# A change to a kernel

A Trainium2 kernel in raw Bass. Each change is traced through the code before it is run; then its result is given, and at the end why.

## The inputs

From the reference program:

~~~python
kernel_name = 'mk_flamingo_gated_d2_seqx_r4_9e2513'
~~~

The reference program's inputs, by name, type and shape:

~~~text
x: float32 [8, 256, 256]
ctx_1024: float32 [8, 120, 256]
mask_SxS2_fk0: float32 [256, 120]
g_xattn: float32 [2]
g_ffn: float32 [2]
L0_xattn_Wq: float32 [256, 256]
L0_xattn_Wkv: float32 [512, 256]
L0_xattn_Wout: float32 [256, 256]
L0_ffn_W_fc: float32 [1024, 256]
L0_ffn_b_fc: float32 [1024]
L0_ffn_A_fc: float32 [16, 256]
L0_ffn_B_fc: float32 [1024, 16]
L0_ffn_W_proj: float32 [256, 1024]
L0_ffn_b_proj: float32 [256]
L0_ffn_A_proj: float32 [16, 1024]
L0_ffn_B_proj: float32 [256, 16]
L1_xattn_Wq: float32 [256, 256]
L1_xattn_Wkv: float32 [256, 512]
L1_ffn_gate_query: float32 [16, 256]
L1_ffn_log_temp: float32 []
L1_ffn_w1: float32 [16, 256, 1024]
L1_ffn_b1: float32 [16, 1024]
L1_ffn_w2: float32 [16, 1024, 256]
L1_ffn_b2: float32 [16, 256]
~~~

## The kernel

This version passes the check below. Parts that the changes do not touch are left out, as marked.

~~~python
from contextlib import ExitStack
import concourse.bass as bass
from concourse import mybir
F32 = mybir.dt.float32
BF16 = mybir.dt.bfloat16
I32 = mybir.dt.int32
ALU = mybir.AluOpType
ACT = mybir.ActivationFunctionType
AX = mybir.AxisListType
P = 128
EPS = 1e-5
ROUND = 12582912.0
class Sig:
    def __init__(self, sem, per=0):
        self.sem, self.per, self.n = sem, per, 0
    def up(self, ins):
        self.n += 1
# ... lines 18 to 25 stand in the diff
    FF = w_fc.shape[0]
    E, _, DFF = w1.shape
    R = a_fc.shape[0]
    CAP = 64
    NT, KT, FT = S // P, D // P, FF // P
    T = B * NT
    EF = DFF // P
    ISQ = 1.0 / 16.0
    SINK = 6
    assert B * E == P and D == 256 and FF == DFF == 1024
    with ExitStack() as cx:
        def sb(name, shape, dt=F32):
            return cx.enter_context(nc.sbuf_tensor(name, shape, dt))
        def sem(name):
            return cx.enter_context(nc.semaphore(name))
        ident = sb("ident", [P, P])
# ... lines 42 to 45 left out
        identb = sb("identb", [P, P], BF16)
# ... lines 47 to 57 left out
        xs = sb("xs", [P, T, D])
        gates4 = sb("gates4", [P, 4])
        xh = sb("xh", [P, T, D], BF16)
        xl = sb("xl", [P, T, D], BF16)
        tlog = sb("tlog", [P, NT, B, E])
        b1T = sb("b1T", [P, EF, E])
        ARENA = 41984
        arena = sb("arena", [P, ARENA])
        at = [0]
        def carve(shape, dt=F32):
            n = 1
            for s in shape:
                n *= s
            words = n if dt != BF16 else (n + 1) // 2
            v = arena[:, at[0]:at[0] + words]
            at[0] += words
            assert at[0] <= ARENA, at[0]
            if dt != F32:
                v = v.bitcast(dt)
            names = "abcdef"[:len(shape)]
            if len(shape) == 1:
                return v
            return v.rearrange(f"p ({' '.join(names)}) -> p {' '.join(names)}",
                               **{c: s for c, s in zip(names, shape)})
        ctxn = carve([B, D])
        maskr = carve([NT, C])
        wnat = carve([2 + 4 + 2, D])
        wfn = carve([FT, D])
        wpn_at = at[0]
        wpn = carve([KT, FF])
        wq1s = carve([KT, D])
        wkv1s = carve([KT, 2 * D])
        afc = carve([D])
        apj = carve([FF])
        bfn = carve([FT, R])
        bpn = carve([KT, R])
# ... lines 94 to 108 stand in the diff
        bpb = carve([D])
        ltb = carve([1])
        wmx = carve([2])
# ... lines 112 to 157 stand in the diff
        kbd_ready = sig("kbd_ready", 2)
        q_mm, q_ready = sig("q_mm", 1), sig("q_ready", 1)
        s_mm, s_masked, s_max, s_sub, s_exp = (sig(n, 8) for n in ("s_mm", "s_masked", "s_max", "s_sub", "s_exp"))
# ... lines 161 to 174 stand in the diff
        stored = sem("stored")
        ld_w1, ld_w2, ld_b2 = sig("ld_w1", 16), sig("ld_w2", 16), sig("ld_b2", 16)
# ... lines 177 to 180 left out
        m2_mm, y_t, yh_ready, yl_ready = sig("m2_mm", 2), sig("y_t", 2), sig("yh_ready", 2), sig("yl_ready", 2)
        yg_ready = sig("yg_ready", 8)
# ... lines 183 to 190 stand in the diff
        w1h, w1l = [carve([2, KT, DFF], BF16) for _ in range(2)]
        w2h, w2l = [carve([2, EF, D], BF16) for _ in range(2)]
        xgh, xgl = [carve([2, KT, B * CAP], BF16) for _ in range(2)]
        hh, hl = [carve([EF, B * CAP], BF16) for _ in range(2)]
# ... lines 195 to 198 left out
        at[0] = 0
# ... lines 200 to 220 left out
        def _(sp):
# ... lines 222 to 249 stand in the diff
            with eng.Fori(2, B - 1) as i:
                iteration(eng, i, first=True, rest=True, tail=True, ahead=True)
            iteration(eng, B - 1, first=True, rest=True, tail=True)
# ... lines 253 to 259 stand in the diff
            for m in range(KT):
                kb = k0T[:, m, bass.ds(b * C, C)] if not isinstance(b, int) else k0T[:, m, b * C:b * C + C]
                kbd_ready.up(pool.tensor_tensor(kbd[:, m], kb.unsqueeze(1).broadcast_to([P, 8, C]),
                                                blk8[:, :].unsqueeze(2).broadcast_to([P, 8, C]), ALU.mult))
        def pool_sub(pool, b, s):
# ... lines 265 to 290 stand in the diff
        @block.gpsimd
        def _(pool):
            pool.memset(ident[:, :], 0.0).then_inc(consts_made, 1)
# ... lines 294 to 306 left out
            pool.tensor_copy(identb[:, :], ident[:, :]).then_inc(consts_made, 1)
# ... lines 308 to 311 left out
                               base=E - 1, pattern=[[E, B], [0, E]], channel_multiplier=-1).then_inc(consts_made, 1)
# ... lines 313 to 339 stand in the diff
        def at_batch(t, b):
# ... lines 341 to 354 stand in the diff
                if s == 4:
# ... lines 356 to 373 stand in the diff
                    pe_scores(pe, b, s + 2)
                if s >= 1:
                    weighted(s - 1)
            def hidden(j):
                if not rest:
                    return
                if j >= 2:
# ... lines 381 to 395 stand in the diff
                pe_transposed(pe, 1, p)
            step(1)
            if rest:
                xT_ready[1].wait(pe, p, 1)
# ... lines 400 to 408 left out
            if tail:
# ... lines 410 to 417 stand in the diff
            step(3)
# ... lines 419 to 424 left out
                pe_transposed(pe, 2, p)
# ... lines 426 to 432 stand in the diff
                pe_transposed(pe, 0, i + 1)
# ... lines 434 to 450 left out
            if first:
# ... lines 452 to 454 left out
                elif tail:
                    t_ready.wait(pe, c, 1)
# ... lines 457 to 470 left out
            if first:
# ... lines 472 to 478 stand in the diff
                s_masked.wait(pe, i, 8)
                pe_scores(pe, i + 1, 1)
        def pe_prep(pe):
            n = [0]
            def group():
                if n[0] >= 8:
                    pe.wait_ge(prep_ev, n[0] - 7)
                n[0] += 1
                return (n[0] - 1) % 8
            def done(last):
                last.then_inc(prep_mm, 1)
            def put(g, c0, src, parts):
# ... lines 491 to 503 stand in the diff
                    for j in range(4):
                        last = put(g, j * C, ctxn[0:C, 4 * bh + j, k * P:k * P + P], C)
                    done(last)
            pe.wait_ge(ld_misc, 16 * N_MISC)
# ... lines 508 to 514 left out
            pe.wait_ge(prep_ev, 8)
            for m in range(KT):
                for half in range(2):
                    g = group()
                    for k in range(KT):
# ... lines 520 to 525 stand in the diff
                    for k in range(KT):
# ... lines 527 to 536 left out
            pe.wait_ge(ld_ffn, 16 * N_FFN)
# ... lines 538 to 542 left out
            g = group()
# ... lines 544 to 578 stand in the diff
            kbd_ready.wait(pe, 0, 2)
# ... lines 580 to 585 stand in the diff
                dve.wait_ge(prep_mm, n[0] + 1)
# ... lines 587 to 593 stand in the diff
            for k in range(KT):
                for bh in range(2):
# ... lines 596 to 650 stand in the diff
                s.up(dve.bn_stats(st[:, n, :], tiles(xs, b)[:, n, :]))
            s.wait(dve, b, 2)
            dve.memset(scratch[:, :], 0.0)
            for n in range(NT):
                s.up(dve.bn_aggr(mv[:, n, :], st[:, n, :]))
# ... lines 656 to 666 stand in the diff
                s_exp.wait(dve, b, s - 1)
            elif not (isinstance(b, int) and b == 0):
                s_exp.wait(dve, b - 1, 7 + s)
# ... lines 670 to 674 left out
        def dve_iteration(dve, i, first=False, rest=False, tail=False, ahead=False):
            b, p, c = i, i - 1, i - 2
            xb, xp = tiles(xs, b) if first else None, tiles(xs, p) if rest else None
# ... lines 678 to 680 left out
            def normalise(n):
# ... lines 682 to 685 left out
                att_ready.up(dve.reciprocal(rden[:, :], o[:, :, A]))
# ... lines 687 to 711 stand in the diff
                                                   scalar=gates4[:, 2:3], in1=xp, op0=ALU.mult, op1=ALU.add))
# ... lines 713 to 716 left out
            mask_max(6)
# ... lines 718 to 726 stand in the diff
                m1_ready.up(dve.tensor_reduce(nm1[:, :], bank(7)[:, 0:NT * C].rearrange("p (n c) -> p n c", n=NT),
# ... lines 728 to 744 left out
            if first:
                wo_mm.wait(dve, b, 1)
# ... lines 747 to 752 stand in the diff
            if first:
                x_attn0.wait(dve, b, 1)
# ... lines 755 to 780 stand in the diff
            def transposed(s):
                if not first:
                    return
# ... lines 784 to 790 stand in the diff
            def gelus(fs):
                if not rest:
                    return
# ... lines 794 to 801 stand in the diff
                act_xT(act, 1, p)
# ... lines 803 to 806 left out
            if tail:
# ... lines 808 to 816 stand in the diff
            transposed(4)
# ... lines 818 to 823 left out
            if rest:
                q1_mm.wait(act, p, 1)
# ... lines 826 to 829 left out
            if rest:
                m1_ready.wait(act, p, 2)
                for n in range(NT):
                    e1_ready.up(act.activation(E1[:, n, :], bank(7)[:, n * C:n * C + C], ACT.Exp,
                                               bias=nm1[:, n:n + 1], scale=ISQ, accum_out=sm1[:, n:n + 1]))
            if ahead:
                act_queries(act, i + 1)
            if rest:
                p1T_mm.wait(act, p, 1)
                p1T_ready.up(act.activation(PT1[0:C, :, :],
# ... lines 840 to 846 stand in the diff
        def _(act):
# ... lines 848 to 854 stand in the diff
            run(act, act_iteration)
# ... lines 856 to 858 left out
        def _(dve):
# ... lines 860 to 862 left out
            def step(ins):
                route_dve.n += 1
                ins.then_inc(route_dve.sem, 1)
                dve.wait_ge(route_dve.sem, route_dve.n)
            def bc(v, k=E):
                return v.unsqueeze(2).broadcast_to([P, NT * B, k])
            dve.wait_ge(t_ready.sem, B)
# ... lines 870 to 915 left out
        def _(act):
            act.wait_ge(route_dve.sem, 2)
            act.activation(ex.rearrange("p n j -> p (n j)"), tn.rearrange("p n j -> p (n j)"), ACT.Exp).then_inc(route_act, 1)
            act.wait_ge(route_dve.sem, 3)
            act.activation(ls[:, :], ls[:, :], ACT.Ln).then_inc(route_act, 1)
            act.wait_ge(route_dve.sem, 6)
            act.activation(KA[:, :], bank(0)[:, 0:S], ACT.Exp, bias=rm[:, 1:2], accum_out=rm[:, 2:3]).then_inc(route_act, 1)
            act.wait_ge(route_pe, 2)
            act.activation(KB.rearrange("p n j -> p (n j)"), bank(3)[:, 0:S], ACT.Copy).then_inc(route_act, 1)
            act.wait_ge(route_pe, 3 + 2 * (SINK - 2))
            act.activation(lnU[:, :], bank(4)[:, 0:S], ACT.Ln).then_inc(route_act, 1)
            act.wait_ge(route_dve.sem, 26)
            act.activation(aff[:, :], t6[:, :], ACT.Exp, bias=rm[:, 1:2], accum_out=rm[:, 4:5]).then_inc(route_act, 1)
        @block.tensor
        def _(pe):
            pe.wait_ge(route_dve.sem, 4)
# ... lines 932 to 938 left out
            for it in range(SINK - 2):
                pe.wait_ge(route_dve.sem, 8 + 4 * it)
# ... lines 941 to 945 left out
                pe.wait_ge(route_dve.sem, 9 + 4 * it)
# ... lines 947 to 949 left out
            pe.wait_ge(route_dve.sem, 25)
            pe.matmul(bank(4)[:, 0:S], blkB[:, :], KA[:, :], start=True, stop=True).then_inc(route_pe, 1)
            pe.wait_ge(route_dve.sem, 48)
# ... lines 953 to 962 left out
        def _(sp):
            def load(e, par):
# ... lines 965 to 967 left out
                sp.dma_start(w1r, w1_dram[:, one(w1, e)].rearrange("p a k f -> p (a k) f")).then_inc(ld_w1.sem, 16)
# ... lines 969 to 971 left out
                sp.dma_start(w2r, w2_dram[:, one(w2, e)].rearrange("p a f d -> p (a f) d")).then_inc(ld_w2.sem, 16)
# ... lines 973 to 986 left out
        def _(pool):
# ... lines 988 to 1015 left out
        def _(pe):
# ... lines 1017 to 1048 left out
            def expert(e, par, ahead, pair=0):
# ... lines 1050 to 1053 left out
                for f in range(EF):
                    if f >= 3:
                        gelu_ready.wait(pe, e, f - 2)
                    first = True
# ... lines 1058 to 1260 left out
~~~

## The check

Each version is built for the chip and then run in the instruction-level simulator with its race detector on. The run must end, and the outputs must be finite and agree with the reference within bounds. A version can fail by a data race, a semaphore race, a deadlock, NaN or inf, wrong values, a read of memory that it has not written, or a refusal by the build. The simulator fills memory that was never written with NaN and refuses most reads of bytes that still belong to an earlier tile. The race detector takes semaphore waits and drains, with what follows from them, as order. Queue order serves between TensorE's matmuls and transposes, except in the row-tile case below; on another engine it does not order a compute instruction's write after an earlier compute instruction's read, whatever the distance. It also counts as data races, when nothing orders them, two engines on one PSUM bank and 32-partition quadrant, reads included; two matmuls from different row tiles of one tiling mode into one bank and quadrant; and two Pool instructions in which different Q7 cores both read or both write the same 16 partitions, the cores being counted from each operand's start partition. A wait on an engine's compute instruction covers its earlier compute instructions. Most reads of SBUF or PSUM bytes last written under another tensor's name are refused, padding included.

## Change 1, to the kernel above

~~~diff
--- before.py
+++ after.py
@@ -18,8 +18,8 @@
         ins.then_inc(self.sem, 1)
     def wait(self, eng, b, k):
         eng.wait_ge(self.sem, b * self.per + k)
-def build(nc, x, ctx_1024, mask, g_xattn, g_ffn, wq0, wkv0, wout0, w_fc, b_fc, a_fc, bb_fc, w_proj, b_proj,
-          a_proj, bb_proj, wq1, wkv1, gate_query, log_temp, w1, b1, w2, b2, out):
+def build(nc, x, ctx_1024, mask, g_xattn, g_ffn, wq0_in, wkv0, wout0, w_fc, b_fc, a_fc, bb_fc, w_proj, b_proj,
+          a_proj, bb_proj, wq1_in, wkv1, gate_query, log_temp, w1, b1, w2, b2, out):
     B, S, D = x.shape
     C = ctx_1024.shape[1]
     H, A = 16, D // 16
@@ -94,15 +94,18 @@
         gqn = carve([D])
         bfT = carve([FF])
         bpT = carve([D])
+        raw_end = at[0]
         w0T = carve([KT, 8 * P])
-        W1T = carve([KT, FF])
-        W2T = carve([FT, D])
+        W1 = carve([2, KT, FF], BF16)
+        W2 = carve([2, FT, D], BF16)
+        wq0 = carve([2, KT, D], BF16)
+        wq1 = carve([2, KT, D], BF16)
+        gq = carve([2, KT, E], BF16)
         ctxT = carve([KT, B * C])
         k0T = carve([KT, B * C])
         k1T = carve([KT, B * C])
-        V0 = carve([B, H, A + 1])
+        V0 = carve([2, B, H, A + 1], BF16)
         V1 = carve([B, D])
-        gqT = carve([KT, E])
         bfcT = carve([FT])
         b8n = carve([P])
         b1n = carve([DFF])
@@ -112,46 +115,54 @@
         wsc = carve([4, 2])
         dense_end = at[0]
         LNS = ("attn0", "ffn0", "attn1", "ffn1")
-        def norm_buffers():
-            return carve([NT, D]), carve([KT, S]), carve([NT, 6]), carve([NT, 2]), carve([NT]), carve([NT])
+        def norm_buffers(split=True):
+            return (carve([NT, D]), carve([2, KT, S], BF16), carve([NT, 6]), carve([NT, 2]), carve([NT]), carve([NT]),
+                    carve([2, NT, D], BF16) if split else None)
         buf_a = norm_buffers()
         qT = carve([KT, S])
         kbd = wnat.rearrange("p j d -> p (j d)")[:, 0:KT * 8 * C].rearrange("p (k h c) -> p k h c", k=KT, h=8)
         Tb = carve([2, 4, C])
-        Eb = carve([2, 4, C])
         mx = carve([2, 4])
-        PT = carve([2, 4, P])
+        qTb = carve([KT, S])
         rden = carve([H])
         att = carve([NT, D])
-        hT = wfn
+        hs = wfn.rearrange("p j d -> p (j d)").bitcast(BF16).rearrange("p (i f s) -> p i f s", i=2, f=FT)
         nm1 = carve([NT])
         sm1 = carve([NT])
         ri1 = carve([NT])
         here, at[0] = at[0], wpn_at
         buf_b = norm_buffers()
-        qTb = carve([KT, S])
         assert at[0] <= wpn_at + KT * FF
+        at[0] = wpn_at + KT * FF
+        Eb = carve([2, 4, C])
+        Es = carve([2, 2, 4, C], BF16)
+        PT = carve([2, 2, 4, P], BF16)
+        attT = carve([KT, S])
+        hid = carve([4, S])
+        assert at[0] <= raw_end
         at[0] = 0
         E1 = carve([NT, C])
         PT1 = carve([NT, P])
-        buf_c = norm_buffers()
+        buf_c = norm_buffers(split=False)
         assert at[0] <= B * D
         at[0] = here
-        assert at[0] <= ARENA, at[0]
+        assert at[0] <= ARENA - 4608, at[0]
         bufs = [buf_a, buf_b, buf_b, buf_c]
         T_BANK = [0, 5, 5, 5]
         ps = cx.enter_context(nc.psum_tensor("ps", [P, 8, 512], F32))
         def bank(n, words=512):
             return ps[:, n, 0:words]
-        ld_misc, ld_w, ld_ffn, ld_x = sem("ld_misc"), sem("ld_w"), sem("ld_ffn"), sem("ld_x")
+        ld_misc, ld_ffn, ld_x = sem("ld_misc"), sem("ld_ffn"), sem("ld_x")
+        ld_w0, ld_ctx, ld_w1s = sem("ld_w0"), sem("ld_ctx"), sem("ld_w1s")
         const_ready = sem("const_ready")
         consts_made = sem("consts_made")
         absmax_ready, allmax_ready, quant_step = sem("absmax_ready"), sem("allmax_ready"), sem("quant_step")
+        fc_quantised, proj_quantised, prep_hi, wq_hi = sem("fc_quantised"), sem("proj_quantised"), sem("prep_hi"), sem("wq_hi")
         prep_mm, prep_ev = sem("prep_mm"), sem("prep_ev")
         gate_act = sem("gate_act")
         def sig(name, per):
             return Sig(sem(name), per)
-        ln_dve = [sig(f"ln_dve_{n}", 7) for n in LNS]
+        ln_dve = [sig(f"ln_dve_{n}", 9) for n in LNS]
         rstd_ready = [sig(f"rstd_{n}", 1) for n in LNS]
         xT_mm = [sig(f"xT_mm_{n}", 1) for n in LNS]
         xT_ready = [sig(f"xT_ready_{n}", 1) for n in LNS]
@@ -161,14 +172,17 @@
         pT_mm, pT_ready, av_mm = sig("pT_mm", 8), sig("pT_ready", 8), sig("av_mm", 8)
         att_ready = sig("att_ready", 4)
         attT_mm, attT_ready, wo_mm, x_attn0 = sig("attT_mm", 1), sig("attT_ready", 1), sig("wo_mm", 1), sig("x_attn0", 1)
+        es_hi, es_lo = sig("es_hi", 8), sig("es_lo", 8)
+        hf_ready = sig("hf_ready", 8)
         h_mm, h_ready, f_mm, x_ffn0 = sig("h_mm", 4), sig("h_ready", 8), sig("f_mm", 1), sig("x_ffn0", 2)
         q1_mm, q1_ready, s1_mm, m1_ready, e1_ready = (sig(n, p) for n, p in (
             ("q1_mm", 1), ("q1_ready", 1), ("s1_mm", 1), ("m1_ready", 2), ("e1_ready", 2)))
         p1T_mm, p1T_ready, av1_mm, r1_ready, x_attn1 = (sig(n, p) for n, p in (
             ("p1T_mm", 1), ("p1T_ready", 1), ("av1_mm", 1), ("r1_ready", 2), ("x_attn1", 2)))
-        xh_ready, xl_ready, g_mm, t_ready = (sig(n, 1) for n in ("xh_ready", "xl_ready", "g_mm", "t_ready"))
-        N_MISC, N_W, N_FFN, N_X = 8, 6, 6, 4
+        g_mm, t_ready = sig("g_mm", 1), sig("t_ready", 1)
+        N_MISC, N_FFN, N_X = 7, 6, 5
         CONSTS = 12
+        PREP = 36
         EV_K0 = 13
         route_dve, route_act, route_pe = Sig(sem("route_dve")), sem("route_act"), sem("route_pe")
         ROUTED = 53
@@ -183,8 +197,6 @@
         gs_ready, gst_mm = (sig(n, NT) for n in ("gs_ready", "gst_mm"))
         gt2_act, gt2_dve = (sig(n, 1) for n in ("gt2_act", "gt2_dve"))
         c_mm, out_ready = sig("c_mm", 1), sig("out_ready", 1)
-        def psb(n):
-            return ps[:, n, :].bitcast(BF16)
         at[0] = 0
         YH, YL = [carve([E // 2, B, D], BF16) for _ in range(2)]
         w1h_at = at[0]
@@ -222,28 +234,29 @@
             def ld(dst, src, s):
                 sp.dma_start(dst, src).then_inc(s, 16)
             xv = x.rearrange("b (n p) d -> p (b n) d", p=P)
-            ld(ctxn[0:C], ctx_1024.rearrange("b c d -> c b d"), ld_w)
-            ld(wnat[:, 0:2], wq0.rearrange("(j p) d -> p j d", p=P), ld_w)
-            ld(wnat[:, 2:6], wkv0.rearrange("(j p) d -> p j d", p=P), ld_w)
-            ld(wnat[:, 6:8], wout0.rearrange("(j p) d -> p j d", p=P), ld_w)
-            ld(wq1s, wq1.rearrange("(k p) n -> p k n", p=P), ld_w)
-            ld(wkv1s, wkv1.rearrange("(k p) n -> p k n", p=P), ld_w)
+            ld(wnat[:, 0:2], wq0_in.rearrange("(j p) d -> p j d", p=P), ld_w0)
+            ld(wnat[:, 2:6], wkv0.rearrange("(j p) d -> p j d", p=P), ld_w0)
+            ld(wnat[:, 6:8], wout0.rearrange("(j p) d -> p j d", p=P), ld_w0)
+            ld(ctxn[0:C], ctx_1024.rearrange("b c d -> c b d"), ld_ctx)
+            ld(wkv1s, wkv1.rearrange("(k p) n -> p k n", p=P), ld_w1s)
+            ld(wq1s, wq1_in.rearrange("(k p) n -> p k n", p=P), ld_w1s)
+            ld(gates4[:, 0:2], g_xattn.rearrange("(a d) -> a d", a=1).broadcast_to([P, 2]), ld_misc)
+            ld(gates4[:, 2:4], g_ffn.rearrange("(a d) -> a d", a=1).broadcast_to([P, 2]), ld_misc)
+            ld(ltb, log_temp.rearrange("(a d) -> a d", a=1).broadcast_to([P, 1]), ld_misc)
+            ld(gqn[0:E], gate_query, ld_misc)
+            ld(b8n[0:FT], b_fc.rearrange("(j p) -> j p", p=P), ld_misc)
+            ld(b1n[0:E], b1, ld_misc)
+            ld(bpb, b_proj.rearrange("(a d) -> a d", a=1).broadcast_to([P, D]), ld_misc)
             ld(wfn, w_fc.rearrange("(j p) d -> p j d", p=P), ld_ffn)
             ld(wpn, w_proj.rearrange("(j p) d -> p j d", p=P), ld_ffn)
             ld(bfn, bb_fc.rearrange("(j p) r -> p j r", p=P), ld_ffn)
             ld(bpn, bb_proj.rearrange("(j p) r -> p j r", p=P), ld_ffn)
             ld(afc[0:R], a_fc, ld_ffn)
             ld(apj[0:R], a_proj, ld_ffn)
-            for q in range(4):
+            ld(xs[:, 0:4, :], xv[:, 0:4, :], ld_x)
+            ld(maskr, mask.rearrange("(n p) c -> p n c", p=P), ld_x)
+            for q in range(1, 4):
                 ld(xs[:, 4 * q:4 * q + 4, :], xv[:, 4 * q:4 * q + 4, :], ld_x)
-            ld(maskr, mask.rearrange("(n p) c -> p n c", p=P), ld_misc)
-            ld(gqn[0:E], gate_query, ld_misc)
-            ld(b8n[0:FT], b_fc.rearrange("(j p) -> j p", p=P), ld_misc)
-            ld(b1n[0:E], b1, ld_misc)
-            ld(bpb, b_proj.rearrange("(a d) -> a d", a=1).broadcast_to([P, D]), ld_misc)
-            ld(ltb, log_temp.rearrange("(a d) -> a d", a=1).broadcast_to([P, 1]), ld_misc)
-            ld(gates4[:, 0:2], g_xattn.rearrange("(a d) -> a d", a=1).broadcast_to([P, 2]), ld_misc)
-            ld(gates4[:, 2:4], g_ffn.rearrange("(a d) -> a d", a=1).broadcast_to([P, 2]), ld_misc)
         def run(eng, iteration):
             iteration(eng, 0, first=True, ahead=True)
             iteration(eng, 1, first=True, rest=True, ahead=True)
@@ -253,7 +266,7 @@
             iteration(eng, B, rest=True, tail=True)
             iteration(eng, B + 1, tail=True)
         def pool_rstd(pool, L, b):
-            _, _, _, _, vpe, y0 = bufs[L]
+            vpe, y0 = bufs[L][4:6]
             ln_dve[L].wait(pool, b, 5)
             rstd_ready[L].up(pool.tensor_tensor(y0, vpe, mhalf[:, :], ALU.pow))
         def pool_keys(pool, b):
@@ -265,26 +278,47 @@
             s_max.wait(pool, b, s + 1)
             s_sub.up(pool.tensor_tensor(Tb[:, s % 2], Tb[:, s % 2],
                                         mx[:, s % 2].unsqueeze(2).broadcast_to([P, 4, C]), ALU.subtract))
+        def pool_low(pool, b, s):
+            es_hi.wait(pool, b, s + 1)
+            es_lo.up(pool.tensor_tensor(Es[:, s % 2, 1], Eb[:, s % 2], Es[:, s % 2, 0], ALU.subtract))
         def pool_iteration(pool, i, first=False, rest=False, tail=False, ahead=False):
             def sub(s):
                 if first:
                     pool_sub(pool, i, s)
+            def low(s):
+                if first:
+                    pool_low(pool, i, s)
+            def hidden(fs):
+                if rest:
+                    for f in fs:
+                        hf_ready.wait(pool, i - 1, f + 1)
+                        h_ready.up(pool.tensor_tensor(hs[:, 1, f, :], hid[:, f % 4], hs[:, 0, f, :], ALU.subtract))
             if rest:
                 pool_rstd(pool, 1, i - 1)
+            low(1)
             sub(2)
+            low(2)
             sub(3)
+            low(3)
+            hidden(range(4))
             if tail:
                 pool_rstd(pool, 3, i - 2)
             sub(4)
+            hidden(range(4, 8))
+            low(4)
             sub(5)
+            low(5)
             if rest:
                 pool_rstd(pool, 2, i - 1)
             sub(6)
+            low(6)
             sub(7)
+            low(7)
             if ahead:
                 pool_rstd(pool, 0, i + 1)
                 pool_keys(pool, i + 1)
                 pool_sub(pool, i + 1, 0)
+                pool_low(pool, i + 1, 0)
                 pool_sub(pool, i + 1, 1)
         def tiles(t, b):
             return t[:, bass.ds(b * NT, NT), :] if not isinstance(b, int) else t[:, b * NT:b * NT + NT, :]
@@ -313,27 +347,45 @@
             pool.wait_ge(consts_made, CONSTS)
             pool.wait_ge(absmax_ready, 2)
             pool.partition_all_reduce(wsc[:, 0], wmx[:, :], P, bass.bass_isa.ReduceOp.max).then_inc(allmax_ready, 1)
+            pool.wait_ge(quant_step, 2)
+            pool.tensor_scalar(wpn, wpn, wsc[:, 2, 1:2], ROUND, ALU.mult, ALU.add).then_inc(proj_quantised, 1)
+            pool.wait_ge(proj_quantised, 1)
+            pool.tensor_scalar(wpn, wpn, ROUND, 127.0, ALU.subtract, ALU.min).then_inc(proj_quantised, 1)
+            pool.wait_ge(proj_quantised, 2)
+            pool.tensor_scalar(wpn, wpn, -128.0, wsc[:, 1, 1:2], ALU.max, ALU.mult).then_inc(proj_quantised, 1)
             pool.wait_ge(prep_ev, EV_K0)
             pool_rstd(pool, 0, 0)
             pool_keys(pool, 0)
             pool_sub(pool, 0, 0)
+            pool_low(pool, 0, 0)
             pool_sub(pool, 0, 1)
             run(pool, pool_iteration)
         def transpose(pe, dst, src, parts=P):
             return pe.transpose(dst, src, ident[0:parts, 0:parts])
+        def psb(n):
+            return ps[:, n, :].bitcast(BF16)
+        def three(a, b):
+            return ((a[0], b[0]), (a[0], b[1]), (a[1], b[0]))
+        def xn_parts(L, b):
+            if L == 3:
+                return tiles(xh, b), tiles(xl, b)
+            return bufs[L][6][:, 0], bufs[L][6][:, 1]
         def pe_transposed(pe, L, b):
-            xn = bufs[L][0]
-            ln_dve[L].wait(pe, b, 7)
-            for k in range(KT):
-                for n in range(NT):
-                    last = transpose(pe, bank(T_BANK[L])[:, k * S + n * P:k * S + n * P + P],
-                                     xn[:, n, k * P:k * P + P])
+            ln_dve[L].wait(pe, b, 9)
+            for i, part in enumerate(xn_parts(L, b)):
+                for k in range(KT):
+                    for n in range(NT):
+                        c0 = (i * KT + k) * S + n * P
+                        last = pe.transpose(psb(T_BANK[L])[:, c0:c0 + P], part[:, n, k * P:k * P + P], identb[:, :])
             xT_mm[L].up(last)
-        def project(pe, to, w, wcol, xT):
+        def parts(t):
+            return t[:, 0], t[:, 1]
+        def project(pe, to, w, xT):
             for m in range(KT):
                 for k in range(KT):
-                    last = pe.matmul(bank(to)[:, m * S:m * S + S], w[:, k, wcol + m * P:wcol + m * P + P], xT[:, k, :],
-                                     start=(k == 0), stop=(k == KT - 1))
+                    for q, (wp, xp) in enumerate(three(parts(w), parts(xT))):
+                        last = pe.matmul(bank(to)[:, m * S:m * S + S], wp[:, k, m * P:m * P + P], xp[:, k, :],
+                                         start=(k == q == 0), stop=(k == KT - 1 and q == 2))
             return last
         def col(t, k, b):
             return t[:, k, bass.ds(b * C, C)] if not isinstance(b, int) else t[:, k, b * C:b * C + C]
@@ -341,14 +393,14 @@
             return t[:, bass.ds(b, 1)] if not isinstance(b, int) else t[:, b:b + 1]
         def pe_queries(pe, b):
             xT_ready[0].wait(pe, b, 1)
-            q_mm.up(project(pe, 0, w0T, 0, buf_a[1]))
+            q_mm.up(project(pe, 0, wq0, buf_a[1]))
         def pe_scores(pe, b, s):
             n, g = s // 4, s % 4
             s_mm.up(pe.matmul(bank(1 + s % 2, 4 * C), qT[:, g // 2, n * P:n * P + P],
                               kbd[:, g // 2, 4 * (g % 2):4 * (g % 2) + 4, :], start=True, stop=True))
         def pe_iteration(pe, i, first=False, rest=False, tail=False, ahead=False):
             b, p, c = i, i - 1, i - 2
-            xT, xTb, xTc = buf_a[1], buf_b[1], buf_c[1]
+            xTb, xTc = parts(buf_b[1]), parts(buf_c[1])
             def weighted(s):
                 n, g = s // 4, s % 4
                 pT_ready.wait(pe, b, s + 1)
@@ -356,18 +408,20 @@
                     att_ready.wait(pe, b, 2)
                 for h in range(4):
                     hh = 4 * g + h
-                    last = pe.matmul(bank(4)[:, hh * (A + 1):(hh + 1) * (A + 1)], PT[0:C, s % 2, h, :],
-                                     at_batch(V0, b)[0:C, :, hh, :].rearrange("p a c -> p (a c)"),
-                                     start=True, stop=True)
+                    for q, (pp, vp) in enumerate(three(parts(PT[0:C, s % 2]), parts(V0[0:C]))):
+                        last = pe.matmul(bank(4)[:, hh * (A + 1):(hh + 1) * (A + 1)], pp[:, h, :],
+                                         at_batch(vp, b)[:, :, hh, :].rearrange("p a c -> p (a c)"),
+                                         start=(q == 0), stop=(q == 2))
                 av_mm.up(last)
             def step(s):
                 if not first:
                     return
-                s_exp.wait(pe, b, s + 1)
+                es_lo.wait(pe, b, s + 1)
                 if s >= 1:
                     pT_ready.wait(pe, b, s)
-                for h in range(4):
-                    last = transpose(pe, bank(3)[0:C, h * P:h * P + P], Eb[:, s % 2, h, :])
+                for i, part in enumerate(parts(Es[:, s % 2])):
+                    for h in range(4):
+                        last = pe.transpose(psb(3)[0:C, (4 * i + h) * P:(4 * i + h + 1) * P], part[:, h, :], identb[:, :])
                 pT_mm.up(last)
                 if s + 2 < 8:
                     s_masked.wait(pe, b, s + 1)
@@ -381,15 +435,17 @@
                     h_ready.wait(pe, p, 2 * j - 2)
                 for f in (2 * j, 2 * j + 1):
                     for k in range(KT):
-                        last = pe.matmul(bank(6 + j % 2)[:, (f % 2) * S:(f % 2) * S + S],
-                                         W1T[:, k, f * P:f * P + P], xTb[:, k, :],
-                                         start=(k == 0), stop=(k == KT - 1))
+                        for q, (wp, xp) in enumerate(three(parts(W1), xTb)):
+                            last = pe.matmul(bank(6 + j % 2)[:, (f % 2) * S:(f % 2) * S + S],
+                                             wp[:, k, f * P:f * P + P], xp[:, k, :],
+                                             start=(k == q == 0), stop=(k == KT - 1 and q == 2))
                 h_mm.up(last)
             def ffn_out(n, fs):
                 for f in fs:
                     h_ready.wait(pe, p, f + 1)
-                    last = pe.matmul(bank(5)[:, n * D:n * D + D], hT[:, f, n * P:n * P + P], W2T[:, f, :],
-                                     start=(f == 0), stop=(f == FT - 1))
+                    for q, (hp, wp) in enumerate(three(parts(hs), parts(W2))):
+                        last = pe.matmul(bank(5)[:, n * D:n * D + D], hp[:, f, n * P:n * P + P], wp[:, f, :],
+                                         start=(f == q == 0), stop=(f == FT - 1 and q == 2))
                 return last
             step(0)
             if rest:
@@ -410,8 +466,9 @@
                 xT_ready[3].wait(pe, c, 1)
                 for n in range(NT):
                     for k in range(KT):
-                        last = pe.matmul(bank(0)[:, n * E:n * E + E], xTc[:, k, n * P:n * P + P], gqT[:, k, :],
-                                         start=(k == 0), stop=(k == KT - 1))
+                        for q, (xp, gp) in enumerate(three(xTc, parts(gq))):
+                            last = pe.matmul(bank(0)[:, n * E:n * E + E], xp[:, k, n * P:n * P + P], gp[:, k, :],
+                                             start=(k == q == 0), stop=(k == KT - 1 and q == 2))
                 g_mm.up(last)
             if rest:
                 ffn_out(0, range(6))
@@ -426,7 +483,7 @@
             step(6)
             if rest:
                 xT_ready[2].wait(pe, p, 1)
-                q1_mm.up(project(pe, 6, wq1s, 0, xTb))
+                q1_mm.up(project(pe, 6, wq1, buf_b[1]))
             if ahead:
                 if tail:
                     t_ready.wait(pe, c, 1)
@@ -472,7 +529,7 @@
                 attT_ready.wait(pe, b, 1)
                 for n in range(NT):
                     for k in range(KT):
-                        last = pe.matmul(bank(0)[:, n * D:n * D + D], xT[:, k, n * P:n * P + P], w0T[:, k, 6 * P:8 * P],
+                        last = pe.matmul(bank(0)[:, n * D:n * D + D], attT[:, k, n * P:n * P + P], w0T[:, k, 6 * P:8 * P],
                                          start=(k == 0), stop=(k == KT - 1))
                 wo_mm.up(last)
             if ahead:
@@ -491,13 +548,14 @@
                 w = src.shape[-1]
                 return transpose(pe, bank(g)[0:w, c0:c0 + parts], src, parts)
             pe.wait_ge(consts_made, CONSTS)
-            pe.wait_ge(ld_w, 16 * N_W)
+            pe.wait_ge(ld_w0, 16 * 3)
             for k in range(KT):
                 for jh in range(2):
                     g = group()
                     for j in range(4):
                         last = put(g, j * P, wnat[:, 4 * jh + j, k * P:k * P + P], P)
                     done(last)
+            pe.wait_ge(ld_ctx, 16)
             for k in range(KT):
                 for bh in range(2):
                     g = group()
@@ -520,6 +578,7 @@
                         last = pe.matmul(bank(g, 4 * C), w0T[:, k, D + m * P:D + m * P + P],
                                          ctxT[:, k, half * 4 * C:(half + 1) * 4 * C], start=(k == 0), stop=(k == 1))
                     done(last)
+            pe.wait_ge(ld_w1s, 16 * 2)
             for m in range(KT):
                 for half in range(2):
                     g = group()
@@ -544,35 +603,33 @@
             for j in range(KT):
                 last = put(g, j * P, bpn[:, j, :], P)
             done(last)
-            pe.wait_ge(quant_step, 8)
+            pe.wait_ge(fc_quantised, 1)
+            pe.wait_ge(prep_ev, 28)
             for k in range(KT):
                 for half in range(2):
                     g = group()
                     for j in range(4):
-                        last = put(g, j * P, wfn[:, 4 * half + j, k * P:k * P + P], P)
+                        f = 4 * half + j
+                        pe.matmul(bank(g)[:, j * P:j * P + P], wfn[:, f, k * P:k * P + P], ident[:, :],
+                                  start=True, stop=False)
+                        last = pe.matmul(bank(g)[:, j * P:j * P + P], afc[0:R, k * P:k * P + P],
+                                         bfT[0:R, f * P:f * P + P], start=False, stop=True)
                     done(last)
-            pe.wait_ge(prep_ev, 28)
-            for k in range(KT):
-                for half in range(2):
-                    g = group()
-                    done(pe.matmul(bank(g), afc[0:R, k * P:k * P + P], bfT[0:R, half * 512:half * 512 + 512],
-                                   start=True, stop=True))
+            pe.wait_ge(proj_quantised, 3)
             for q in range(4):
                 g = group()
                 for f in range(2):
+                    F = slice((2 * q + f) * P, (2 * q + f + 1) * P)
                     for j in range(KT):
-                        last = put(g, f * D + j * P, wpn[:, j, (2 * q + f) * P:(2 * q + f + 1) * P], P)
-                done(last)
-            for q in range(4):
-                g = group()
-                for f in range(2):
-                    last = pe.matmul(bank(g)[:, f * D:f * D + D], apj[0:R, (2 * q + f) * P:(2 * q + f + 1) * P],
-                                     bpT[0:R, :], start=True, stop=True)
+                        c0 = f * D + j * P
+                        pe.matmul(bank(g)[:, c0:c0 + P], wpn[:, j, F], ident[:, :], start=True, stop=False)
+                        last = pe.matmul(bank(g)[:, c0:c0 + P], apj[0:R, F], bpT[0:R, j * P:j * P + P],
+                                         start=False, stop=True)
                 done(last)
         @block.tensor
         def _(pe):
             pe_prep(pe)
-            pe.wait_ge(prep_ev, 44)
+            pe.wait_ge(prep_ev, PREP)
             pe_transposed(pe, 0, 0)
             pe_queries(pe, 0)
             q_ready.wait(pe, 0, 1)
@@ -580,6 +637,12 @@
             pe_scores(pe, 0, 0)
             pe_scores(pe, 0, 1)
             run(pe, pe_iteration)
+        def weight_pieces():
+            for k in range(KT):
+                for half in range(2):
+                    yield W1[:, :, k, half * 512:half * 512 + 512]
+            for q in range(4):
+                yield W2[:, :, 2 * q:2 * q + 2, :].rearrange("p i f d -> p i (f d)")
         def dve_prep(dve):
             n = [0]
             def evac(ins_of, *args):
@@ -587,7 +650,8 @@
                 last = ins_of(n[0] % 8)
                 last.then_inc(prep_ev, 1)
                 n[0] += 1
-            dve.memset(V0[:, :, :, A:A + 1], 1.0)
+            dve.memset(V0[:, 0, :, :, A:A + 1], 1.0)
+            dve.memset(V0[:, 1, :, :, A:A + 1], 0.0)
             for k in range(KT):
                 for jh in range(2):
                     evac(lambda g: dve.tensor_copy(w0T[:, k, jh * 512:jh * 512 + 512], bank(g)))
@@ -596,55 +660,60 @@
                     evac(lambda g: dve.tensor_copy(ctxT[:, k, bh * 480:bh * 480 + 480], bank(g, 480)))
             def small(g):
                 dve.tensor_copy(bfcT[:, :], bank(g)[:, 0:FT])
-                dve.tensor_copy(gqT[:, :, :], bank(g)[:, 16:16 + KT * E].rearrange("p (k e) -> p k e", k=KT))
+                dve.wait_ge(prep_hi, 1)
+                dve.tensor_tensor(gq[:, 1], bank(g)[:, 16:16 + KT * E].rearrange("p (k e) -> p k e", k=KT), gq[:, 0],
+                                  ALU.subtract)
                 return dve.tensor_copy(b1T[:, :, :], bank(g)[:, 64:64 + EF * E].rearrange("p (k e) -> p k e", k=EF))
             evac(small)
-            for dst in (k0T, k1T):
-                for m in range(KT):
-                    for half in range(2):
-                        evac(lambda g: dve.tensor_copy(dst[:, m, half * 480:half * 480 + 480], bank(g, 480)))
+            for m in range(KT):
+                for half in range(2):
+                    evac(lambda g: dve.tensor_copy(k0T[:, m, half * 480:half * 480 + 480], bank(g, 480)))
+            dve.wait_ge(wq_hi, 2)
+            dve.tensor_tensor(wq0[:, 1], w0T[:, :, 0:D], wq0[:, 0], ALU.subtract)
+            dve.tensor_tensor(wq1[:, 1], wq1s, wq1[:, 0], ALU.subtract)
+            def absmax(i, w):
+                dve.wait_ge(ld_ffn, 16 * N_FFN)
+                dve.tensor_reduce(wmx[:, i:i + 1], w, AX.XY, ALU.max, apply_absolute_value=True).then_inc(absmax_ready, 1)
+            def step_size():
+                dve.wait_ge(allmax_ready, 1)
+                dve.tensor_scalar(wsc[:, 1], wsc[:, 0], 1.0 / 127.0, None, ALU.mult).then_inc(quant_step, 1)
+                dve.wait_ge(quant_step, 1)
+                dve.reciprocal(wsc[:, 2], wsc[:, 1]).then_inc(quant_step, 1)
+                dve.wait_ge(quant_step, 2)
+            def rounded():
+                dve.tensor_scalar(wfn, wfn, wsc[:, 2, 0:1], ROUND, ALU.mult, ALU.add).then_inc(quant_step, 1)
+                dve.wait_ge(quant_step, 3)
+            def clipped():
+                dve.tensor_scalar(wfn, wfn, ROUND, 127.0, ALU.subtract, ALU.min).then_inc(quant_step, 1)
+                dve.wait_ge(quant_step, 4)
+            def scaled():
+                dve.tensor_scalar(wfn, wfn, -128.0, wsc[:, 1, 0:1], ALU.max, ALU.mult).then_inc(fc_quantised, 1)
+            between = {14: lambda: absmax(0, wfn), 16: lambda: absmax(1, wpn), 18: step_size, 19: rounded,
+                       21: clipped, 23: scaled}
+            for m in range(KT):
+                for half in range(2):
+                    evac(lambda g: dve.tensor_copy(k1T[:, m, half * 480:half * 480 + 480], bank(g, 480)))
+                    between.get(n[0] - 1, lambda: None)()
             def values(g, b):
-                dve.tensor_copy(V0[0:C, b, :, 0:A], bank(g)[0:C, 0:D].rearrange("p (h a) -> p h a", h=H))
+                dve.wait_ge(prep_hi, 2 + b)
+                dve.tensor_tensor(V0[0:C, 1, b, :, 0:A], bank(g)[0:C, 0:D].rearrange("p (h a) -> p h a", h=H),
+                                  V0[0:C, 0, b, :, 0:A], ALU.subtract)
                 return dve.tensor_copy(V1[0:C, b, :], bank(g)[0:C, D:2 * D])
             for b in range(B):
                 evac(lambda g: values(g, b))
-            dve.wait_ge(ld_ffn, 16 * N_FFN)
-            dve.tensor_reduce(wmx[:, 0:1], wfn, AX.XY, ALU.max, apply_absolute_value=True).then_inc(absmax_ready, 1)
-            dve.tensor_reduce(wmx[:, 1:2], wpn, AX.XY, ALU.max, apply_absolute_value=True).then_inc(absmax_ready, 1)
-            dve.wait_ge(allmax_ready, 1)
-            dve.tensor_scalar(wsc[:, 1], wsc[:, 0], 1.0 / 127.0, None, ALU.mult).then_inc(quant_step, 1)
-            dve.wait_ge(quant_step, 1)
-            dve.reciprocal(wsc[:, 2], wsc[:, 1]).then_inc(quant_step, 1)
-            dve.wait_ge(quant_step, 2)
-            for i, w in ((0, wfn), (1, wpn)):
-                dve.tensor_scalar(w, w, wsc[:, 2, i:i + 1], ROUND, ALU.mult, ALU.add).then_inc(quant_step, 1)
-            dve.wait_ge(quant_step, 4)
-            for w in (wfn, wpn):
-                dve.tensor_scalar(w, w, ROUND, 127.0, ALU.subtract, ALU.min).then_inc(quant_step, 1)
-            dve.wait_ge(quant_step, 6)
-            for i, w in ((0, wfn), (1, wpn)):
-                dve.tensor_scalar(w, w, -128.0, wsc[:, 1, i:i + 1], ALU.max, ALU.mult).then_inc(quant_step, 1)
+                between.get(n[0] - 1, lambda: None)()
             dve.wait_ge(gate_act, 2)
-            dve.tensor_scalar(bpb[:, :], bpb[:, :], gates4[:, 2:3], None, ALU.mult).then_inc(quant_step, 1)
+            dve.tensor_scalar(bpb[:, :], bpb[:, :], gates4[:, 2:3], None, ALU.mult)
             for half in range(2):
                 evac(lambda g: dve.tensor_scalar(bfT[0:R, half * 512:half * 512 + 512], bank(g)[0:R, :], 2.0, None, ALU.mult))
             evac(lambda g: dve.tensor_scalar(bpT[0:R, :], bank(g)[0:R, 0:D], 2.0, None, ALU.mult))
-            for k in range(KT):
-                for half in range(2):
-                    evac(lambda g: dve.tensor_copy(W1T[:, k, half * 512:half * 512 + 512], bank(g)))
-            dve.wait_ge(prep_ev, 32)
-            for k in range(KT):
-                for half in range(2):
-                    evac(lambda g: dve.tensor_tensor(W1T[:, k, half * 512:half * 512 + 512],
-                                                     W1T[:, k, half * 512:half * 512 + 512], bank(g), ALU.add))
-            for q in range(4):
-                evac(lambda g: dve.tensor_copy(W2T[:, 2 * q:2 * q + 2, :].rearrange("p f d -> p (f d)"), bank(g)))
-            dve.wait_ge(prep_ev, 40)
-            for q in range(4):
-                v = W2T[:, 2 * q:2 * q + 2, :].rearrange("p f d -> p (f d)")
-                evac(lambda g: dve.tensor_tensor(v, v, bank(g), ALU.add))
+            def weights(g, w, i):
+                dve.wait_ge(prep_hi, 10 + i)
+                return dve.tensor_tensor(w[:, 1], bank(g), w[:, 0], ALU.subtract)
+            for i, w in enumerate(weight_pieces()):
+                evac(lambda g: weights(g, w, i))
         def dve_stats(dve, L, b):
-            _, _, st, mv, vpe, _ = bufs[L]
+            st, mv, vpe = bufs[L][2:5]
             s = ln_dve[L]
             dve.memset(scratch[:, :], 0.0)
             for n in range(NT):
@@ -656,11 +725,23 @@
             s.wait(dve, b, 4)
             s.up(dve.tensor_scalar(vpe, mv[:, :, 1], EPS, None, ALU.add))
         def dve_normed(dve, L, b):
-            xn, _, _, mv, _, y0 = bufs[L]
+            xn, mv, y0 = bufs[L][0], bufs[L][3], bufs[L][5]
             rstd_ready[L].wait(dve, b, 1)
             for n in range(NT):
                 ln_dve[L].up(dve.tensor_scalar(xn[:, n, :], tiles(xs, b)[:, n, :], mv[:, n, 0:1], y0[:, n:n + 1],
                                                ALU.subtract, ALU.mult))
+            hi, lo = xn_parts(L, b)
+            ln_dve[L].wait(dve, b, 7)
+            ln_dve[L].up(dve.tensor_copy(hi, xn))
+            ln_dve[L].wait(dve, b, 8)
+            ln_dve[L].up(dve.tensor_tensor(lo, xn, hi, ALU.subtract))
+        def dve_high(dve, b, s):
+            s_exp.wait(dve, b, s + 1)
+            if s >= 2:
+                pT_mm.wait(dve, b, s - 1)
+            elif not (isinstance(b, int) and b == 0):
+                pT_mm.wait(dve, b - 1, 7 + s)
+            es_hi.up(dve.tensor_copy(Es[:, s % 2, 0], Eb[:, s % 2]))
         def dve_mask_max(dve, b, s):
             s_mm.wait(dve, b, s + 1)
             if s >= 2:
@@ -687,25 +768,32 @@
                 att_ready.wait(dve, b, 2 * n + 1)
                 att_ready.up(dve.tensor_tensor(att[:, n, :].rearrange("p (h a) -> p h a", h=H), o[:, :, 0:A],
                                                rden[:, :].unsqueeze(2).broadcast_to([P, H, A]), ALU.mult))
+            def high(s):
+                if first:
+                    dve_high(dve, b, s)
             if rest:
                 dve_stats(dve, 1, p)
+            high(1)
+            if rest:
+                dve_normed(dve, 1, p)
             mask_max(2)
-            if rest:
-                dve_normed(dve, 1, p)
             mask_max(3)
+            high(2)
             if tail:
                 dve_stats(dve, 3, c)
+            high(3)
+            if tail:
                 dve_normed(dve, 3, c)
             mask_max(4)
             if tail:
-                xh_ready.wait(dve, c, 1)
-                xl_ready.up(dve.tensor_tensor(tiles(xl, c), buf_c[0], tiles(xh, c), ALU.subtract))
                 g_mm.wait(dve, c, 1)
                 tl = tlog[:, :, bass.ds(c, 1), :] if not isinstance(c, int) else tlog[:, :, c:c + 1, :]
                 t_ready.up(dve.tensor_scalar(tl.rearrange("p n a e -> p n (a e)"),
                                              bank(0)[:, 0:NT * E].rearrange("p (n e) -> p n e", n=NT),
                                              ltb[:, 0:1], None, ALU.mult))
+            high(4)
             mask_max(5)
+            high(5)
             if rest:
                 f_mm.wait(dve, p, 1)
                 x_ffn0.up(dve.scalar_tensor_tensor(out=xp, in0=bank(5).rearrange("p (n d) -> p n d", n=NT),
@@ -718,9 +806,12 @@
             normalise(0)
             if rest:
                 dve_normed(dve, 2, p)
+            high(6)
             mask_max(7)
             if ahead:
                 dve_stats(dve, 0, i + 1)
+            high(7)
+            if ahead:
                 dve_normed(dve, 0, i + 1)
             if rest:
                 s1_mm.wait(dve, p, 1)
@@ -747,6 +838,7 @@
                 x_attn0.up(dve.scalar_tensor_tensor(out=xb, in0=bank(0).rearrange("p (n d) -> p n d", n=NT),
                                                     scalar=gates4[:, 0:1], in1=xb, op0=ALU.mult, op1=ALU.add))
             if ahead:
+                dve_high(dve, i + 1, 0)
                 dve_mask_max(dve, i + 1, 1)
             if rest:
                 x_attn1.wait(dve, p, 2)
@@ -755,26 +847,27 @@
         @block.vector
         def _(dve):
             dve_prep(dve)
-            dve.wait_ge(ld_x, 64)
+            dve.wait_ge(ld_x, 16 * N_X)
             dve_stats(dve, 0, 0)
             dve_normed(dve, 0, 0)
             dve_mask_max(dve, 0, 0)
+            dve_high(dve, 0, 0)
             dve_mask_max(dve, 0, 1)
             run(dve, dve_iteration)
         def copy_512(act, dst, src):
             return act.activation(dst.rearrange("p k s -> p (k s)"), bank(src), ACT.Copy)
         def act_xT(act, L, b):
             xT_mm[L].wait(act, b, 1)
-            xT_ready[L].up(copy_512(act, bufs[L][1], T_BANK[L]))
+            xT_ready[L].up(act.activation(bufs[L][1].rearrange("p i k s -> p (i k s)"), psb(T_BANK[L]), ACT.Copy))
         def act_queries(act, b):
             q_mm.wait(act, b, 1)
             q_ready.up(copy_512(act, qT, 0))
         def act_exp(act, b, s):
             s_sub.wait(act, b, s + 1)
             if s >= 2:
-                pT_mm.wait(act, b, s - 1)
+                es_lo.wait(act, b, s - 1)
             elif not (isinstance(b, int) and b == 0):
-                pT_mm.wait(act, b - 1, 7 + s)
+                es_lo.wait(act, b - 1, 7 + s)
             s_exp.up(act.activation(Eb[:, s % 2], Tb[:, s % 2], ACT.Exp, scale=ISQ))
         def act_iteration(act, i, first=False, rest=False, tail=False, ahead=False):
             b, p, c = i, i - 1, i - 2
@@ -784,7 +877,7 @@
                 pT_mm.wait(act, b, s + 1)
                 if s >= 2:
                     av_mm.wait(act, b, s - 1)
-                pT_ready.up(act.activation(PT[0:C, s % 2], bank(3)[0:C].rearrange("p (h q) -> p h q", h=4), ACT.Copy))
+                pT_ready.up(act.activation(PT[0:C, s % 2].rearrange("p i h q -> p (i h q)"), psb(3)[0:C], ACT.Copy))
             def exps(s):
                 if first:
                     act_exp(act, b, s)
@@ -794,8 +887,12 @@
                 for f in fs:
                     j = f // 2
                     h_mm.wait(act, p, j + 1)
-                    h_ready.up(act.activation(hT[:, f, :], bank(6 + j % 2)[:, (f % 2) * S:(f % 2) * S + S],
-                                              ACT.Gelu, bias=bfcT[:, f:f + 1]))
+                    if f >= 4:
+                        h_ready.wait(act, p, f - 3)
+                    for dst in (hs[:, 0, f, :], hid[:, f % 4]):
+                        ins = act.activation(dst, bank(6 + j % 2)[:, (f % 2) * S:(f % 2) * S + S],
+                                             ACT.Gelu, bias=bfcT[:, f:f + 1])
+                    hf_ready.up(ins)
             exps(1)
             transposed(0)
             if rest:
@@ -808,9 +905,6 @@
                 act_xT(act, 3, c)
             transposed(2)
             gelus(range(4, 8))
-            if tail:
-                ln_dve[3].wait(act, c, 7)
-                xh_ready.up(act.activation(tiles(xh, c), buf_c[0], ACT.Copy))
             exps(4)
             transposed(3)
             exps(5)
@@ -840,7 +934,7 @@
                                             bank(5)[0:C, 0:NT * P].rearrange("p (n q) -> p n q", n=NT), ACT.Copy))
             if first:
                 attT_mm.wait(act, b, 1)
-                attT_ready.up(copy_512(act, buf_a[1], 0))
+                attT_ready.up(copy_512(act, attT, 0))
             if ahead:
                 act_exp(act, i + 1, 0)
         @block.scalar
@@ -848,7 +942,19 @@
             act.wait_ge(ld_misc, 16 * N_MISC)
             act.activation(gates4[:, :], gates4[:, :], ACT.Tanh).then_inc(gate_act, 1)
             act.activation(ltb[:, :], ltb[:, :], ACT.Exp, scale=-1.0).then_inc(gate_act, 1)
-            act.wait_ge(prep_ev, 44)
+            act.wait_ge(prep_mm, 9)
+            act.activation(gq[:, 0], bank(0)[:, 16:16 + KT * E].rearrange("p (k e) -> p k e", k=KT),
+                           ACT.Copy).then_inc(prep_hi, 1)
+            act.activation(wq0[:, 0], w0T[:, :, 0:D], ACT.Copy).then_inc(wq_hi, 1)
+            act.wait_ge(ld_w1s, 16 * 2)
+            act.activation(wq1[:, 0], wq1s, ACT.Copy).then_inc(wq_hi, 1)
+            for b in range(B):
+                act.wait_ge(prep_mm, 18 + b)
+                act.activation(V0[0:C, 0, b, :, 0:A], bank((17 + b) % 8)[0:C, 0:D].rearrange("p (h a) -> p h a", h=H),
+                               ACT.Copy).then_inc(prep_hi, 1)
+            for i, w in enumerate(weight_pieces()):
+                act.wait_ge(prep_mm, 29 + i)
+                act.activation(w[:, 0], bank((28 + i) % 8), ACT.Copy).then_inc(prep_hi, 1)
             act_xT(act, 0, 0)
             act_queries(act, 0)
             act_exp(act, 0, 0)
~~~

### Trace

1. The hunks in order.
- build: wq0 and wq1 become wq0_in and wq1_in.
- Carves: W1, W2, wq0, wq1, gq and V0 become bf16 hi/lo pairs, and raw_end is new.
- Dense buffers: norm_buffers gains bf16 parts. hs replaces hT over wfn. Eb, Es, PT, attT and hid move over dead raw weights. qTb moves.
- Semaphores: ld_w is split into ld_w0, ld_ctx and ld_w1s. fc_quantised, proj_quantised, prep_hi, wq_hi, es_hi, es_lo and hf_ready are new, and PREP = 36.
- SP: loads are reordered, N_MISC 7, N_X 5.
- Pool: the proj quantiser, pool_low and hidden.
- PE: bf16 transposes into psb, and three-term products. Prep sums quantised weights and adapters in PSUM.
- DVE: prep subtracts the high parts, the fc quantiser is interleaved, and dve_high is new.
- ACT: makes high parts in prep, runs gelu twice, waits es_lo.

2. Space. 4*C = 480 gives C = 120, T = 16 gives B = 8, E = 16, NT = KT = 2, S = 256. The raw area after wpn is 512+1024+256+1024+10R+256+1024+256 = 4352+10R words. The new tenants take 960+960+1024+512+1024 = 4480, so R of 13 or more is needed; a failing assert is not shown. The dense total is 35477+10R against 37376. R is at most 128 because it is a partition count, so this fits; at R = 64 the gap is 37376-36117 = 1259 words, 5036 bytes. buf_b is 1556 words against 2048. buf_c with E1 and PT1 is 240+256+1044 = 1540 against 2048. All fit.

3. Shapes of the new operands. psb(n) holds 1024 bf16. In pe_transposed the last c0 is 3*256+128 = 896, ending at 1024. In step the last column is 8*128 = 1024. A bf16 transpose writing bf16 at unit step and even length, each run starting on a 4-byte boundary, puts each element at its own address, as the Trainium skill's PSUM page states. hs needs 2*8*256 = 4096 bf16, exactly the 2048 words of wfn. `three` yields three products, with start at k = q = 0 and stop at the last; groups in a bank follow one another. Legal.

4. Score loop. Could Es[s%2, 0] be overwritten while PE still reads it? dve_high for s = 2 waits pT_mm 1, which is step(0). Step(0) waited es_lo 1, so Pool's read is covered too. For batch 1, s = 0, it waits pT_mm of batch 0 at 7, which is slot 6. Pool's write to Es[.., 1] follows es_hi, hence the same wait. Eb: act_exp waits es_lo s-1, which follows both the DVE and the Pool read. Ordered.

5. hid and hs. For f = 4, ACT waits h_ready 1, Pool's read of hid[0]. For f = 7 it waits 4. For the next batch's f = 0, gelu waits h_mm, which PE raises after the earlier ffn_out waited h_ready 8. PE's hidden(2) waits h_ready 2, which follows hf_ready 2, so bank 6 has been read. Ordered.

6. Could Pool's hidden deadlock? ffn_out(0, range(6)) needs Pool's hidden f = 5, after sub(4), which needs mask_max(4). The score 4 it needs is issued by step(2). low(3) needs s_exp 4 and pT_mm 2 only, so nothing waits on step(3). Lines 400-408 and 803-806 are left out, so the exact interleaving cannot be closed; no cycle shows in the printed lines.

7. Prep counts. Groups: w0T 4, ctxT 4, small 1, k0T 4 (13 = EV_K0), k1T 4, values 8 (25), bfT 2 and bpT 1 (28), W1 4, W2 4 (36 = PREP). prep_hi: gq gives 1, values give 2 to 9, weights 10 to 17. The waits `2 + b` and `10 + i` agree. ACT's values wait prep_mm 18+b and bank (17+b)%8 match group index 17+b. Numbers agree.

8. Do ACT and DVE meet on a PSUM bank during prep? In `values` and `weights` every DVE bank read stands after its prep_hi wait, and ACT's read precedes that increment. There it is ordered.

9. In `small` the sequence differs. evac waits `prep_mm, n[0] + 1` with n = 8, so 9, and g = 0. The first line is `dve.tensor_copy(bfcT[:, :], bank(g)[:, 0:FT])`; only then comes `dve.wait_ge(prep_hi, 1)`. ACT waits `prep_mm, 9` and issues `act.activation(gq[:, 0], bank(0)[:, 16:16 + KT * E]...)`. Does anything order the two? ACT waits before it only for ld_misc and prep_mm, neither raised by DVE after that copy. DVE before the copy waits only on prep_mm. Both start from the same count and read bank 0 on all four quadrants. Different columns do not help: the Trainium skill's PSUM page says two engines reading one bank and quadrant collide, disjoint columns included. The check counts that as a data race. prep_hi 1 orders the later gq subtraction after ACT, not the bfcT copy. This is an unordered pair.

10. Next ACT instruction: `act.activation(wq0[:, 0], w0T[:, :, 0:D], ACT.Copy)`. w0T is written by DVE at evacuations 1 to 4; columns 0:256 of k = 1 come from the third (k = 1, jh = 0), needing prep_ev 3. ACT has waited prep_mm 9 only. PE's ninth group waits `prep_ev, n[0] - 7` with n = 8, so prep_ev 1. The wait for prep_ev 8 stands after the left-out lines 508-514, which hold the ninth group. On the printed lines the write of w0T[:, 1, 0:512] is not ordered before ACT's read, a second race. In time, ld_misc probably lets DVE finish first, so the detector's report is the likelier outcome.

11. Remaining places. wq1s is read after ld_w1s by ACT; DVE reads it after wq_hi 2. ACT's own read of wq1s precedes its write to Eb through wq_hi and the DVE chain. Pool's wpn quantising follows quant_step 2, which is after both absmax reads; PE waits proj_quantised 3. DVE's fc steps each wait on the previous one, and PE waits fc_quantised 1. bpb is scaled after gate_act 2 and ld_misc through ACT. These close.

12. Weighing. The bank 0 pair of step 9 is present on every schedule as an absence of order and arises early in prep, before any output. The w0T read of step 10 is of the same kind and comes just after. No build refusal was found, and the deadlock suspicion is not supported. The forecast is a data race, most likely reported on PSUM bank 0 between the Vector copy into bfcT and the Scalar read for gq.

Verdict before the run: it fails with a data race (chance of passing: 6 in 100).

### Result

The version failed with a data race.

~~~text
PsumBankConflict: PSUM bank conflict (core 0): Activation READ(ps) and the earlier DVE READ(ps) both use PSUM bank 0, partitions 0-31, and nothing orders them: the earlier instruction is DVE instruction #11 and engine Activation is only synchronized with DVE instructions through #3.
Prior Instruction I-2627 : DVE TensorCopy wait:S[prep_mm]>=9 out=[dt.float32@arena_set+30128:[[41984, 128], [1, 8]]] in=[dt.float32@ps_set:[[4096, 128], [1, 8]]] 
Current Instruction I-3512 : ACT Activation wait:S[prep_mm]>=9 out=[dt.bfloat16@arena_set+40224:[[83968, 128], [1, 32]]] in=[dt.float32@ps_set+16:[[4096, 128], [1, 32]], 0, 1, 0] func=ActivationFunctionType.Copy  update:S[prep_hi]++1
~~~

## Trying a fix

Step 9 found it. DVE instruction #11 is the `bfcT` copy, I-2627; the Activation read, I-3512, makes `gq[:, 0]`; both wait only `prep_mm` 9. The wait for `prep_hi` must precede that copy. Step 10's `w0T` read needs `prep_ev` 3; synchronization through #3 covers only one evacuation.

~~~diff
--- before.py
+++ after.py
@@ -660,6 +660,6 @@
                     evac(lambda g: dve.tensor_copy(ctxT[:, k, bh * 480:bh * 480 + 480], bank(g, 480)))
             def small(g):
+                dve.wait_ge(prep_hi, 1)
                 dve.tensor_copy(bfcT[:, :], bank(g)[:, 0:FT])
-                dve.wait_ge(prep_hi, 1)
                 dve.tensor_tensor(gq[:, 1], bank(g)[:, 16:16 + KT * E].rearrange("p (k e) -> p k e", k=KT), gq[:, 0],
                                   ALU.subtract)
@@ -946,4 +946,5 @@
             act.activation(gq[:, 0], bank(0)[:, 16:16 + KT * E].rearrange("p (k e) -> p k e", k=KT),
                            ACT.Copy).then_inc(prep_hi, 1)
+            act.wait_ge(prep_ev, 3)
             act.activation(wq0[:, 0], w0T[:, :, 0:D], ACT.Copy).then_inc(wq_hi, 1)
             act.wait_ge(ld_w1s, 16 * 2)
~~~

All Vector reads of bank 0 in `small` now follow the Scalar read through `prep_hi` 1. The third evacuation completes both 0:256 column ranges of `w0T` before `wq0[:, 0]` is made. No cycle arises: `prep_hi` 1 needs only loads and PE's ninth group, and `prep_ev` 3 precedes `small`. No space or increment changes. The main risk is a later race or deadlock in the score loop, parts of which are not printed. Chance of passing: 79 in 100.

The patched version passed the check.

The run confirms that the two hunks together pass the whole check; the patched version was not run on a chip. The first hunk cures the reported bank 0 pair. The `prep_ev` 3 hunk was never tested alone and its race was never reported, so its need rests on the printed lines and on the message's "through #3". Nothing of the change is given up except the freedom of the `bfcT` copy to run beside ACT's read, and of ACT's `w0T` read to run before the third evacuation. The printed lines show no further place to mend.

## Why change 1 failed

The deciding rule is printed in the check and in the Trainium skill's PSUM page: two engines on one bank and quadrant collide, reads and disjoint columns included. In the kernel before the change only DVE read this bank during prep, so the waits between DVE and PE were enough.

A chip is exposed too: that page measured colliding ScalarE and VectorE reads raising an error and mostly returning wrong data. Whether these two short reads overlap was not run.

The trace in hindsight. Step 9 decided it and named the reported pair and the missing order.

Step 6, "so nothing waits on step(3)", is false as written: `high(5)` waits `pT_mm` 4, and so does `transposed(3)`, and step(3) raises it. In the printed lines neither wait stands on the way to Pool's hidden f = 5, so the step's conclusion is not upset.

Step 2 left R open. The message's offset 30128 equals 29968+10R, so R = 16: the overlay has 4512 words for 4480, and the dense total is 35637 of 37376.

Step 10's w0T race is supported by the message's "through #3", since the write of `w0T[:, 1, 0:512]` is DVE #5; the patched version orders it with `act.wait_ge(prep_ev, 3)`. Steps 6 and 10 leaned on left-out lines, and step 10's timing remark was a guess.

To carry over. When a second engine is given a read of a PSUM bank that another engine already evacuates, check that each access of the one engine is ordered before or after each access of the other in the same bank and quadrant, reads included. A wait that stands between two reads of the bank orders only the second. Check too that the new reader is ordered after the last write of the SBUF bytes it takes.
